# A change to a kernel

A Trainium2 kernel in raw Bass. Each change is traced through the code before it is run; then its result is given, and at the end why.

## The inputs

From the reference program:

~~~python
kernel_name = 'mk_adaln_d1_jaxref_r8_4522d5'
~~~

The reference program's inputs, by name, type and shape:

~~~text
L0_attn_x: float32 [4, 512, 128]
L0_attn_Wq: float32 [128, 128]
L0_attn_bq: float32 [128]
L0_attn_Wk: float32 [128, 128]
L0_attn_bk: float32 [128]
L0_attn_Wv: float32 [128, 128]
L0_attn_bv: float32 [128]
L0_attn_Wo: float32 [128, 128]
L0_attn_bo: float32 [128]
L0_attn_gamma: float32 [128]
L0_attn_beta: float32 [128]
L0_ffn_gate_w: float32 [128, 8]
L0_ffn_gate_b: float32 [8]
L0_ffn_w1: float32 [8, 128, 512]
L0_ffn_b1: float32 [8, 512]
L0_ffn_w2: float32 [8, 512, 128]
L0_ffn_b2: float32 [8, 128]
L0_ffn_ln_g: float32 [128]
L0_ffn_ln_b: float32 [128]
L0_c: float32 [4, 128]
L0_wmod: float32 [128, 768]
~~~

## The kernel

This version passes the check below. Parts that the changes do not touch are left out, as marked.

~~~python
import math
from contextlib import ExitStack
import concourse.bass as bass
from concourse import mybir
F32 = mybir.dt.float32
F32R = mybir.dt.float32r
ALU = mybir.AluOpType
ACT = mybir.ActivationFunctionType
AX = mybir.AxisListType
P = 128
EPS = 1e-5
TEMP = 0.9
# ... lines 13 to 15 left out
def build(nc, x, wq, bq, wk, bk, wv, bv, wo, bo, gamma, beta, gate_w, gate_b, w1, b1, w2, b2,
          ln_g, ln_b, c, wmod, out):
    B, T, C = x.shape
    H, DH = 16, C // 16
    E, _, F = w1.shape
    TT = T // P
    NT = B * TT
    QUADS = H // 4
    FC = F // P
    N = B * T
    assert C == P and T == 512 and DH == 8 and FC == 4
# ... lines 27 to 32 left out
    ONE = 1
# ... lines 34 to 43 left out
    UNITS = [[(h, 0, 0)] for h in range(4)] + [[(h, 3, 0), (h, 1, 128)] for h in range(4)] + [
        [(0, 2, 0), (2, 2, 256)], [(1, 2, 0), (3, 2, 256)]]
    NU = len(UNITS)
    PLACE = {(h, ch): u * 512 + col for u, parts in enumerate(UNITS) for h, ch, col in parts}
    NS = NU // 2
    PV_ORDER = [(0, 1), (1, 3), (3, 3), (2, 4)]
    STEPS = QUADS * NFILL
    assert NU == NFILL
    BANKS = [s % 3 for s in range(STEPS - 1)]
# ... lines 53 to 55 left out
    q_rows = nc.dram_tensor("q_rows", [B, H, Q_ROWS, T], F32)
    k_rows = nc.dram_tensor("k_rows", [B, H, K_ROWS, T], F32)
# ... lines 58 to 62 left out
    def row(v):
        return v.rearrange("(o n) -> o n", o=1).to_broadcast([P, v.shape[0]])
    with ExitStack() as whole:
        def sem(name):
            return whole.enter_context(nc.semaphore(name))
        def shared(name, shape, dt=F32):
            return whole.enter_context(nc.sbuf_tensor(name, shape, dt))
        xs = shared("xs", [P, NT, C])
        ident = shared("ident", [P, P])
        cols = shared("cols", [P, NROWS])
        half_neg = shared("half_neg", [P, NT])
        gate_out = shared("gate_out", [P, B, C])
        bias_out = shared("bias_out", [P, B, C])
        h2_hi = shared("h2_hi", [P, N], F32R)
        h2_lo = shared("h2_lo", [P, N], F32R)
        logits = shared("logits", [P, NT, E])
        gate_b_all = shared("gate_b_all", [P, E])
# ... lines 80 to 87 stand in the diff
                eng.wait_ge(go, 1)
            eng.wait_ge(sem_, value)
        with ExitStack() as ctx:
            def sb(name, shape, dt=F32):
                return ctx.enter_context(nc.sbuf_tensor(name, shape, dt))
            def ps(name, shape):
                return ctx.enter_context(nc.psum_tensor(name, shape, F32))
            mask = sb("mask", [P, T])
# ... lines 96 to 107 stand in the diff
            stats = sb("stats", [P, TT, 6])
            mv = sb("mv", [P, TT, 2])
            vare = sb("vare", [P, TT])
            rstd = sb("rstd", [P, TT])
            norm = sb("norm", [P, TT, C])
            hT = sb("hT", [P, T])
            q_out = sb("q_out", [P, 2, T], F32R)
            k_out = sb("k_out", [P, 2, T], F32R)
            v_all = sb("v_all", [P, B, TT, C])
            v_pad = sb("v_pad", [P, TT, H, 32])
            qa = sb("qa", [P, 2, 4, T], F32R)
            ka = sb("ka", [P, 2, T], F32R)
            qb = sb("qb", [P, QUADS, 4, T], F32R)
            kb = sb("kb", [P, QUADS, T], F32R)
            junk = sb("junk", [P, 2, T])
            maxes = sb("maxes", [P, H * TT])
            max_out = sb("max_out", [4 * TT, QUADS, 2, P], F32R)
# ... lines 125 to 136 stand in the diff
            O = ps("O", [P, 512])
            M = ps("M", [P, 512])
            KV = S[:, 1:3, :]
            FIRST_BANKS = 4
            def fill_bank(b, q, f):
                if isinstance(b, int) and b == 0:
# ... lines 143 to 148 stand in the diff
            ident_set, consts_set, mask_set = map(sem, ("ident_set", "consts_set", "mask_set"))
            tail_set, qa_zero, qb_zero = map(sem, ("tail_set", "qa_zero", "qb_zero"))
            cols_ps, cols_set = sem("cols_ps"), sem("cols_set")
            sil_exp, sil_step = sem("sil_exp"), sem("sil_step")
            mod_ps, gmid_ps, gout_ps, modc_set, clamped, modrow_set = map(sem, ("mod_ps", "gmid_ps", "gout_ps", "modc_set", "clamped", "modrow_set"))
            x_stat, x_aggr, x_var, x_rstd, x_norm = map(sem, ("x_stat", "x_aggr", "x_var", "x_rstd", "x_norm"))
            xT_ps, hT_set, q_ps, k_ps, v_ps = map(sem, ("xT_ps", "hT_set", "q_ps", "k_ps", "v_ps"))
            q_hi, q_lo, k_hi, k_lo, v_set, qk_saved = map(sem, ("q_hi", "q_lo", "k_hi", "k_lo", "v_set", "qk_saved"))
            a_in = [sem(f"a_in{s}") for s in range(2)]
            b_in = [sem(f"b_in{q}") for q in range(QUADS)]
            fill_ps, rowmax, maxT_ps, max_hi, max_lo, max_saved = map(sem, ("fill_ps", "rowmax", "maxT_ps", "max_hi", "max_lo", "max_saved"))
            vpad_set, unit_ps, exps, masked, pv_ps, o_out = map(sem, ("vpad_set", "unit_ps", "exps", "masked", "pv_ps", "o_out"))
            oT1_ps, rec_set, onorm_set, oT2_ps, oT_set, y_ps, y_set = map(sem, ("oT1_ps", "rec_set", "onorm_set", "oT2_ps", "oT_set", "y_ps", "y_set"))
            y_stat, y_aggr, y_var, y_rstd, y_norm, y_gated, xb_set, x1_set = map(sem, ("y_stat", "y_aggr", "y_var", "y_rstd", "y_norm", "y_gated", "xb_set", "x1_set"))
            r_stat, r_aggr, r_var, r_rstd, r_norm, rT_ps = map(sem, ("r_stat", "r_aggr", "r_var", "r_rstd", "r_norm", "rT_ps"))
            h2hi_set, h2_set, h2lo_set, lg_ps, lg_set = map(sem, ("h2hi_set", "h2_set", "h2lo_set", "lg_ps", "lg_set"))
            from_one = (x_in, hT_set, q_lo, k_lo, v_set, v_ps, qk_saved, x_norm, xT_ps,
                        exps, h2hi_set, h2_set, lg_set, o_out, oT1_ps, pv_ps, y_ps, oT2_ps, lg_ps, max_saved)
            block = ctx.enter_context(nc.Block())
            @block.sync
            def _(sp):
                sp.wait_ge(go, 1)
                def load_x(b):
                    if b > 0:
                        sp.wait_ge(x_in, ONE + 16 * b)
                    sp.dma_start(xs[:, TT * b:TT * (b + 1), :], x_v[:, TT * b:TT * (b + 1), :]).then_inc(x_in, 16)
# ... lines 175 to 179 left out
                sp.dma_start(wmods[:], wmod).then_inc(mod_in, 16)
# ... lines 181 to 188 left out
                def save(b):
                    for done, src, dst, piece in ((q_lo, q_out, q_rows, Q_PIECE), (k_lo, k_out, k_rows, K_PIECE)):
# ... lines 191 to 195 left out
                def load_a(b, q):
                    if not (isinstance(b, int) and b == 0 and q < 2):
# ... lines 198 to 202 left out
                def load_b(b, nxt, q):
                    if not (isinstance(b, int) and b == 0):
                        wait_apart(sp, unit_ps, NU * (QUADS * (b - 1) + q + 1))
# ... lines 206 to 208 left out
                    elif nxt is not None:
                        load_a(nxt, q + 2 - QUADS)
                    if isinstance(b, int) and b == 0 and q + 2 < B:
                        save(q + 2)
                    wait_apart(sp, max_lo, QUADS * b + q + 1)
# ... lines 214 to 235 left out
                sp.dma_start(w1_raw[:], w1_v[:, 0:2, :]).then_inc(w_in, 16)
                sp.dma_start(w2_raw[:], w2_v[:, 0:2, :, :]).then_inc(w_in, 16)
# ... lines 238 to 243 left out
            def _(pool):
                pool.memset(ident[:], 0.0).then_inc(ident_set, 1)
# ... lines 246 to 251 left out
                pool.memset(half_neg[:], -0.5).then_inc(consts_set, 1)
# ... lines 253 to 257 left out
                def inv_sqrt(var, done, b):
                    pool.wait_ge(var, b + 1)
                    pool.tensor_tensor(rstd[:], vare[:], half_neg[:, 0:TT], ALU.pow).then_inc(done, 1)
# ... lines 261 to 268 left out
                def select(b, q, u):
                    wait_apart(pool, exps, ONE + NU * (QUADS * b + q) + 2 * u + 2)
# ... lines 271 to 281 left out
                def residual(b):
                    pool.tensor_tensor(xs[:, ds(TT * b, TT), :], xs[:, ds(TT * b, TT), :],
                                       bias_mid[:, ds(b), :].to_broadcast([P, TT, C]), ALU.add).then_inc(xb_set, 1)
# ... lines 285 to 305 left out
            def _(pe):
# ... lines 307 to 309 left out
                pe.transpose(M[:, 0:NROWS], rows[:], ident[0:NROWS, 0:NROWS]).then_inc(cols_ps, 1)
                pe.wait_ge(sil_step, 4)
                pe.wait_ge(mod_in, 16)
                for n, j in enumerate((0, 1, 3, 4)):
                    mm = pe.matmul(O[:, n * B:(n + 1) * B], wmods[:, j * C:(j + 1) * C], silu[:], start=True, stop=True)
                mm.then_inc(mod_ps, 1)
# ... lines 316 to 318 left out
                def turn_x(b):
                    pe.wait_ge(x_norm, ONE + TT * b + TT)
                    pe.wait_ge(hT_set, ONE + b)
                    if b >= 3:
                        pe.wait_ge(max_lo, b - 2)
                    for t in range(TT):
                        mm = pe.transpose(M[:, t * P:(t + 1) * P], norm[:, t, :], ident[:])
                    mm.then_inc(xT_ps, 1)
# ... lines 327 to 332 left out
                def project_v(b):
                    pe.wait_ge(v_set, ONE + b)
                    for t in range(TT):
                        mm = pe.matmul(KV[:, 1, t * C:(t + 1) * C], hT[:, t * P:(t + 1) * P], wvs[:], start=True, stop=True)
                    mm.then_inc(v_ps, 1)
                def rowmax_fill(b, q, f):
                    if f == 0:
                        pe.wait_ge(a_in[q % 2], 80 * (2 * b + q // 2 + 1))
                    if isinstance(b, int) and b == 0:
# ... lines 342 to 349 left out
                    for head, tile, col in FILLS[f]:
                        mm = pe.matmul(fill_bank(b, q, f)[:, col:col + P * (tile + 1)], qa[:, q % 2, head, tile * P:(tile + 1) * P],
                                       ka[:, q % 2, 0:P * (tile + 1)], start=True, stop=True, skip_group_check=True)
                    mm.then_inc(fill_ps, 1)
                def max_turn(b, q):
                    pe.wait_ge(rowmax, NMAX * (QUADS * b + q + 1))
                    pe.wait_ge(max_lo, QUADS * b + q)
                    if isinstance(b, int) and b == 0:
                        pe.wait_ge(hT_set, ONE + min(q + 3, B))
                    elif not (isinstance(b, int) and b == 1):
# ... lines 360 to 362 left out
                        elif q == 1:
                            pe.wait_ge(y_set, ended + 1)
                        elif q == 2:
                            pe.wait_ge(h2_set, ONE + ended + 1)
                        else:
                            pe.wait_ge(lg_set, ONE + ended + 1)
                    pe.transpose(M[0:4 * TT, 0:P], maxes[:, 4 * TT * q:4 * TT * (q + 1)], ident[:]).then_inc(maxT_ps, 1)
                def scores(b, q, u):
                    if u == 0:
                        pe.wait_ge(b_in[q], 80 * (b + 1))
                    before = USED_BY[NU * q + u]
                    if not (isinstance(b, int) and b == 0 and before < 0):
                        pe.wait_ge(exps, ONE + NU * QUADS * b + before + 1)
                    for head, ch, col in UNITS[u]:
                        mm = pe.matmul(S[:, BANKS[NU * q + u], col:col + T - P * ch], kb[:, q, ch * P:(ch + 1) * P],
                                       qb[:, q, head, ch * P:T], start=True, stop=True, skip_group_check=True)
                    mm.then_inc(unit_ps, 1)
                def values(b, q, n):
# ... lines 381 to 386 left out
                    for j in range(4):
                        at = PLACE[j, ch]
                        mm = pe.matmul(O[32 * j:32 * j + 32, ch * P:T], v_pad[:, ch, 4 * q + j, :],
                                       probs[:, q % 2, at:at + T - P * ch], start=(n == 0), stop=(n == TT - 1),
                                       tile_position=(0, 32 * j), skip_group_check=True)
                    if n == TT - 1:
                        mm.then_inc(pv_ps, 1)
# ... lines 394 to 411 stand in the diff
                    pe.wait_ge(oT_set, b + 1)
                    if nxt is not None:
                        pe.wait_ge(max_lo, QUADS * nxt + 1)
                    for t in range(TT):
                        pe.matmul(M[:, t * C:(t + 1) * C], oT[:, t * P:(t + 1) * P], wos[:], start=True, stop=False)
                        mm = pe.matmul(M[:, t * C:(t + 1) * C], ones_row[:], bo_all[0:1, :], start=False, stop=True)
                    mm.then_inc(y_ps, 1)
                def end_turn_x(b, nxt):
                    if nxt is not None:
                        pe.wait_ge(max_lo, QUADS * nxt + 2)
                    for t in range(TT):
                        pe.wait_ge(r_norm, TT * b + t + 1)
                        mm = pe.transpose(M[:, t * P:(t + 1) * P], norm[:, t, :], ident[:])
                    mm.then_inc(rT_ps, 1)
                def end_logits(b, nxt):
                    pe.wait_ge(h2_set, ONE + b + 1)
                    if nxt is not None:
                        pe.wait_ge(max_lo, QUADS * nxt + 3)
                    for t in range(TT):
                        mm = pe.matmul(M[:, t * E:(t + 1) * E], h2[:, t * P:(t + 1) * P], gws[:], start=True, stop=True)
                    mm.then_inc(lg_ps, 1)
                def end_step(b, s, nxt):
                    if s in (6, 8, 10, 12):
                        end_heads(b, s // 2 - 3, nxt)
                    elif s == 14:
                        end_turn(b)
                    elif s == 18:
                        end_project(b, nxt)
                    elif s == 30:
                        end_turn_x(b, nxt)
                    elif s == 36:
# ... lines 443 to 464 left out
                for j, bank, done in ((2, gate_banks[0], gmid_ps), (5, gate_banks[1], gout_ps)):
                    for b in range(B):
                        mm = pe.matmul(bank[:, b * C:(b + 1) * C], silu_wide[:, b, :], wmods[:, j * C:(j + 1) * C],
                                       start=True, stop=True)
                    mm.then_inc(done, 1)
# ... lines 470 to 498 left out
            def _(act):
                act.wait_ge(go, 1)
                act.wait_ge(cols_ps, 1)
                act.activation(cols[:], M[:, 0:NROWS], ACT.Copy).then_inc(cols_set, 1)
                act.wait_ge(cols_set, 1)
                act.activation(sil[:, 0, :], cols[:, ROW_C:ROW_C + B], ACT.Exp, scale=-1.0).then_inc(sil_exp, 1)
                with act.Fori(0, B) as b:
# ... lines 506 to 508 left out
                    act.activation(hT[:], M[:], ACT.Identity, scale=modc[:, 1, ds(b)], bias=modc[:, 0, ds(b)]).then_inc(hT_set, 1)
                    act.wait_ge(qk_saved, ONE + 96 * b)
                    act.wait_ge(q_ps, b + 1)
                    act.activation(q_out[:, 0, :], O[:], ACT.Identity, bias=cols[:, ROW_BQ:ROW_BQ + 1]).then_inc(q_hi, 1)
                    act.wait_ge(k_ps, b + 1)
                    act.activation(k_out[:, 0, :], KV[:, 0, :], ACT.Identity, bias=cols[:, ROW_BK:ROW_BK + 1]).then_inc(k_hi, 1)
                def o_copy(b, q):
# ... lines 516 to 518 left out
                    act.activation(o_spread[:, q, :], O[:], ACT.Copy).then_inc(o_out, 1)
# ... lines 520 to 523 left out
                def end_turn(b):
                    act.wait_ge(oT2_ps, ONE + b + 1)
                    act.wait_ge(y_ps, ONE + b)
                    act.activation(oT[:], M[:], ACT.Copy).then_inc(oT_set, 1)
                def end_project(b):
                    act.wait_ge(y_ps, ONE + b + 1)
                    act.activation(ys[:], M[:].rearrange("p (t c) -> p t c", c=C), ACT.Copy).then_inc(y_set, 1)
                def end_h2(b):
                    wait_apart(act, rT_ps, b + 1)
                    act.activation(h2_hi[:, ds(T * b, T)], M[:], ACT.Identity, scale=modc[:, 3, ds(b)],
                                   bias=modc[:, 2, ds(b)]).then_inc(h2hi_set, 1)
                    wait_apart(act, lg_ps, ONE + b)
                    act.activation(h2[:], M[:], ACT.Identity, scale=modc[:, 3, ds(b)], bias=modc[:, 2, ds(b)]).then_inc(h2_set, 1)
                def body(b, prev):
                    for q in range(QUADS):
                        if q >= 1:
                            act.wait_ge(pv_ps, ONE + QUADS * b + q - 1)
                        for u in range(NU):
                            act.wait_ge(unit_ps, NU * (QUADS * b + q) + u + 1)
                            act.activation(probs[:, q % 2, u * 512:(u + 1) * 512], S[:, BANKS[NU * q + u], :],
                                           ACT.Exp, scale=SCALE).then_inc(exps, 1)
# ... lines 545 to 568 left out
            def _(dve):
                dve.wait_ge(go, 1)
                dve.memset(k_tail[:, 0:2 * T], 1.0).then_inc(tail_set, 1)
                dve.memset(k_tail[:, 2 * T:], 0.0).then_inc(tail_set, 1)
                def layer_stats(src, stat, aggr, var, b):
                    for t in range(TT):
                        dve.bn_stats(stats[:, t, :], src(t)).then_inc(stat, 1)
                    for t in range(TT):
                        wait_apart(dve, stat, TT * b + t + 1)
                        dve.bn_aggr(mv[:, t, :], stats[:, t, :]).then_inc(aggr, 1)
                    dve.wait_ge(aggr, TT * b + TT)
                    dve.tensor_scalar(vare[:], mv[:, :, 1], EPS, None, ALU.add).then_inc(var, 1)
                def normalise(src, dst, rs, done, b):
                    dve.wait_ge(rs, b + 1)
                    for t in range(TT):
                        dve.tensor_scalar(dst[:, t, :], src(t), mv[:, t, 0:1], rstd[:, t:t + 1],
                                          ALU.subtract, ALU.mult).then_inc(done, 1)
                def tile_of_x(b):
                    return lambda t: xs[:, ds(TT * b + t), :].rearrange("p o c -> p (o c)")
# ... lines 588 to 591 left out
                def project_low(b):
                    dve.wait_ge(q_hi, b + 1)
                    dve.scalar_tensor_tensor(out=q_out[:, 1, :], in0=O[:], scalar=cols[:, ROW_BQ:ROW_BQ + 1],
                                             in1=q_out[:, 0, :].bitcast(F32), op0=ALU.add, op1=ALU.subtract).then_inc(q_lo, 1)
                    dve.wait_ge(k_hi, b + 1)
                    dve.scalar_tensor_tensor(out=k_out[:, 1, :], in0=KV[:, 0, :], scalar=cols[:, ROW_BK:ROW_BK + 1],
                                             in1=k_out[:, 0, :].bitcast(F32), op0=ALU.add, op1=ALU.subtract).then_inc(k_lo, 1)
                def project_value(b):
                    dve.wait_ge(v_ps, ONE + b + 1)
                    dve.wait_ge(bcast_in, 80)
                    dve.tensor_tensor(v_all[:, b, :, :], KV[:, 1, :].rearrange("p (t c) -> p t c", c=C),
                                      bv_all[:].unsqueeze(1).to_broadcast([P, TT, C]), ALU.add).then_inc(v_set, 1)
# ... lines 604 to 608 left out
                dve.tensor_scalar(sil[:, 1, :], sil[:, 0, :], 1.0, None, ALU.add).then_inc(sil_step, 1)
# ... lines 610 to 612 left out
                dve.tensor_tensor(silu[:], cols[:, ROW_C:ROW_C + B], sil[:, 2, :], ALU.mult).then_inc(sil_step, 1)
                dve.wait_ge(sil_step, 3)
                dve.tensor_copy(silu_wide[:], silu[:].unsqueeze(2).to_broadcast([P, B, P])).then_inc(sil_step, 1)
# ... lines 616 to 619 left out
                dve.tensor_scalar(modc[:, 1:4:2, :], mods[:, 1:4:2, :], 1.0, None, ALU.add).then_inc(modc_set, 1)
# ... lines 621 to 626 left out
                for n, (done, bank, wt, bs, g_dst, b_dst) in enumerate((
                        (gmid_ps, gate_banks[0], gam_all, bet_all, gate_mid, bias_mid),
                        (gout_ps, gate_banks[1], lng_all, lnb_all, gate_out, bias_out))):
                    g = bank.rearrange("p (b c) -> p b c", c=C)
                    dve.wait_ge(done, 1)
                    twice, sign, size, signed = (clamp[:, 4 * n + k] for k in range(4))
                    dve.tensor_scalar(twice, g, 0.0, 2.0, ALU.is_ge, ALU.mult).then_inc(clamped, 1)
                    dve.wait_ge(clamped, 4 * n + 1)
                    dve.tensor_scalar(sign, twice, -1.0, None, ALU.add).then_inc(clamped, 1)
                    dve.scalar_tensor_tensor(out=size, in0=twice, scalar=-1.0, in1=g, op0=ALU.add, op1=ALU.mult).then_inc(clamped, 1)
                    dve.wait_ge(clamped, 4 * n + 3)
                    dve.scalar_tensor_tensor(out=signed, in0=size, scalar=0.25, in1=sign, op0=ALU.max, op1=ALU.mult).then_inc(clamped, 1)
                    dve.wait_ge(clamped, 4 * n + 4)
                    dve.tensor_tensor(g_dst[:], signed, wt[:].unsqueeze(1).to_broadcast([P, B, C]), ALU.mult).then_inc(modrow_set, 1)
                    dve.tensor_tensor(b_dst[:], signed, bs[:].unsqueeze(1).to_broadcast([P, B, C]), ALU.mult).then_inc(modrow_set, 1)
                project_low(1)
                project_value(1)
                def max_fill(b, q, f):
                    wait_apart(dve, fill_ps, NFILL * (QUADS * b + q) + f + 1)
                    k = AFTER[f] - len(FILLS[f])
                    for n, (head, tile, col) in enumerate(FILLS[f]):
                        if not (isinstance(b, int) and b == 0 and q == 0 and k + n < 2):
# ... lines 649 to 651 left out
                        dve.tensor_tensor_reduce(out=junk[:, (k + n) % 2, 0:width], in0=fill_bank(b, q, f)[:, col:col + width],
                                                 in1=mask[:, T - width:T], scale=1.0, scalar=LOWEST, op0=ALU.add,
                                                 op1=ALU.max, accum_out=maxes[:, at:at + 1]).then_inc(rowmax, 1)
                def max_split(b, q):
                    dve.wait_ge(maxT_ps, QUADS * b + q + 1)
                    dve.wait_ge(max_saved, ONE + 32 * QUADS * b)
                    turned = M[0:4 * TT, 0:P]
                    dve.tensor_scalar(max_out[:, q, 0, :], turned, -1.0, None, ALU.mult).then_inc(max_hi, 1)
                    dve.wait_ge(max_hi, QUADS * b + q + 1)
                    dve.scalar_tensor_tensor(out=max_out[:, q, 1, :], in0=turned, scalar=-1.0, in1=max_out[:, q, 0, :].bitcast(F32),
# ... lines 662 to 668 stand in the diff
                    dve.tensor_tensor(o_norm[:, t, :].rearrange("p (h i) -> p h i", i=DH), o[:, :, 0:DH],
                                      rec[:, t, :].unsqueeze(2).to_broadcast([P, H, DH]), ALU.mult).then_inc(onorm_set, 1)
                def end_stats_y(b):
                    wait_apart(dve, y_set, b + 1)
                    layer_stats(lambda t: ys[:, t, :], y_stat, y_aggr, y_var, b)
                def end_gate_y(b):
                    for t in range(TT):
                        dve.scalar_tensor_tensor(out=ys[:, t, :], in0=ys[:, t, :], scalar=mv[:, t, 0:1],
                                                 in1=gate_mid[:, ds(b), :].rearrange("p o c -> p (o c)"),
                                                 op0=ALU.subtract, op1=ALU.mult).then_inc(y_gated, 1)
                def end_residual(b):
                    wait_apart(dve, y_rstd, b + 1)
                    wait_apart(dve, xb_set, b + 1)
                    for t in range(TT):
                        wait_apart(dve, y_gated, TT * b + t + 1)
                        dve.scalar_tensor_tensor(out=tile_of_x(b)(t), in0=ys[:, t, :], scalar=rstd[:, t:t + 1],
                                                 in1=tile_of_x(b)(t), op0=ALU.mult, op1=ALU.add).then_inc(x1_set, 1)
# ... lines 686 to 690 left out
                def end_h2_low(b):
                    dve.wait_ge(h2_set, ONE + b + 1)
                    dve.tensor_tensor(h2_lo[:, ds(T * b, T)], h2[:], h2_hi[:, ds(T * b, T)].bitcast(F32), ALU.subtract).then_inc(h2lo_set, 1)
                def end_logits(b):
                    dve.wait_ge(lg_ps, ONE + b + 1)
                    dve.tensor_tensor(logits[:, ds(TT * b, TT), :], M[:, 0:TT * E].rearrange("p (t e) -> p t e", e=E),
                                      gate_b_all[:].unsqueeze(1).to_broadcast([P, TT, E]), ALU.add).then_inc(lg_set, 1)
                END_STEPS = {19: end_stats_y, 20: end_gate_y, 22: end_residual, 24: end_stats_x,
                             28: end_norm_x, 32: end_h2_low, 37: end_logits}
                def end_step(b, s):
                    if s in (7, 9, 11, 13):
                        end_divide(b, s // 2 - 3)
                    elif s in END_STEPS:
# ... lines 704 to 726 left out
                        if f == 3 and 0 < q < B - 1:
                            project_value(q + 1)
                max_split(0, QUADS - 1)
                dve.wait_ge(modrow_set, 4)
                dve.wait_ge(late_in, 80)
                body(0, None, 1)
# ... lines 733 to 738 stand in the diff
            def sb(name, shape, dt=F32):
                return ctx.enter_context(nc.sbuf_tensor(name, shape, dt))
            def ps(name, shape):
                return ctx.enter_context(nc.psum_tensor(name, shape, F32))
            HALF = N // 2
# ... lines 744 to 751 stand in the diff
            act_hi = sb("act_hi", [P, SLOTS, HALF], F32R)
            act_lo = sb("act_lo", [P, SLOTS, HALF], F32R)
            gate_row = sb("gate_row", [P, 2, N])
            gated = sb("gated", [P, 2, HALF])
            acc = sb("acc", [P, N])
            order = sb("order", [P, E])
            euler = sb("euler", [P, NT])
            top = sb("top", [P, 9, NT])
            pick = sb("pick", [P, 6, NT, E])
            gates = sb("gates", [P, NT, E])
# ... lines 762 to 781 stand in the diff
                sp.wait_ge(gT_set, 1)
                sp.dma_start(gates_dram[:].rearrange("e (t p) -> t e p", p=P), gates_turned[:]).then_inc(gates_saved, 16)
                sp.wait_ge(gates_saved, 16)
                def load_row(e, slot):
                    sp.dma_start(gate_row[:, slot, :], gates_dram[ds(e)].to_broadcast([P, N])).then_inc(row_in[slot], 16)
                for slot in range(2):
                    load_row(slot, slot)
                sp.dma_start(gatesT[:], gates_dram[:]).then_inc(gatesT_in, 16)
                with sp.Fori(0, E // 2 - 1) as i:
                    sp.wait_ge(w_lo, 4 * i + 4)
                    sp.dma_start(w1_raw[:], w1_v[:, ds(2 * i + 2, 2), :]).then_inc(w_in, 16)
                    sp.dma_start(w2_raw[:], w2_v[:, ds(2 * i + 2, 2), :, :]).then_inc(w_in, 16)
# ... lines 794 to 796 left out
                for b in range(B):
                    sp.wait_ge(f_out, TT * (b + 1))
                    sp.dma_start(out_v[:, b * TT:(b + 1) * TT, :], outs[:, b]).then_inc(stored, 16)
                sp.wait_ge(stored, 16 * B)
            @block.gpsimd
            def _(pool):
# ... lines 803 to 807 left out
                pool.tensor_tensor(top[:, 5], euler[:], top[:, 4], ALU.pow).then_inc(below_exp, 1)
                for b in range(B):
                    v = xs[:, b * TT:(b + 1) * TT, :]
                    pool.tensor_tensor(v, v, bias_out[:, b:b + 1, :].to_broadcast([P, TT, C]), ALU.add).then_inc(xo_set, 1)
                def add(e, half):
                    pool.wait_ge(gate_done, 2 * e + half + 1)
                    if not (isinstance(e, int) and e == 0):
                        pool.wait_ge(acc_done, 2 * e + half - 1)
                    a = acc[:, half * HALF:(half + 1) * HALF]
                    if isinstance(e, int) and e == 0:
                        pool.tensor_copy(a, gated[:, half, :]).then_inc(acc_done, 1)
                    else:
                        pool.tensor_tensor(a, a, gated[:, half, :], ALU.add).then_inc(acc_done, 1)
                add(0, 0)
                add(0, 1)
                with pool.Fori(1, E - 1) as e:
                    add(e, 0)
# ... lines 825 to 831 stand in the diff
                    e, half, k = u // UE, u // FC % 2, u % FC
                    if u % UE == 0:
                        pe.wait_ge(w_lo, 4 * i + 2 * e + 1)
                    if isinstance(i, int) and i == 0:
                        if u >= 2:
                            pe.wait_ge(gelu_hi, u - 1)
                    else:
                        pe.wait_ge(gelu_hi, 2 * UE * i + u - 1)
                    for tb in range(2):
                        cols_ = slice(half * HALF + tb * 512, half * HALF + (tb + 1) * 512)
                        for n, (w, h) in enumerate(((w1_hi, h2_hi), (w1_hi, h2_lo), (w1_lo, h2_hi))):
                            mm = pe.matmul(H1[:, u % 2, tb * 512:(tb + 1) * 512], w[:, e, k * P:(k + 1) * P], h[:, cols_],
                                           start=(n == 0), stop=(n == 2))
                    mm.then_inc(h_ps, 1)
                def second(i, u):
                    e, half, k = u // UE, u // FC % 2, u % FC
                    pe.wait_ge(lo_set, 2 * UE * i + u + 1)
                    if u % UE == 0:
                        pe.wait_ge(w_lo, 4 * i + 2 * e + 2)
                    if k == 0:
                        done = 2 * e + half - 1
                        if not (isinstance(i, int) and 4 * i + done <= 0):
                            pe.wait_ge(gate_done, 4 * i + done)
                    for tb in range(2):
                        for n, (w, h) in enumerate(((w2_hi, act_hi), (w2_hi, act_lo), (w2_lo, act_hi))):
                            mm = pe.matmul(Y[:, half, tb * 512:(tb + 1) * 512], w[:, e, k, :],
                                           h[:, u % SLOTS, tb * 512:(tb + 1) * 512],
                                           start=(k == 0 and n == 0), stop=(k == FC - 1 and n == 2), skip_group_check=True)
                    mm.then_inc(mm2, 1)
                for u in range(LAG):
                    first(0, u)
                for u in range(2 * UE):
                    if u == FC - 1:
                        pe.wait_ge(gates_set, 1)
                        pe.transpose(Y[:, 1, 0:P], gates[:].rearrange("p t e -> p (t e)"), ident[:]).then_inc(gT_ps, 1)
# ... lines 867 to 869 left out
                    first(u // (2 * UE) if u + LAG < 2 * UE else 1, (u + LAG) % (2 * UE))
                with pe.Fori(1, E // 2 - 1) as i:
                    for u in range(2 * UE):
                        second(i, u)
                        first(i if u + LAG < 2 * UE else i + 1, (u + LAG) % (2 * UE))
                last = E // 2 - 1
                def turn_out(b):
# ... lines 877 to 881 left out
                    for t in range(TT):
                        o = Y[:, b // 2, (b % 2) * 512 + t * P:(b % 2) * 512 + (t + 1) * P]
                        at = (b * TT + t) * P
                        pe.matmul(o, acc[:, at:at + P], ident[:], start=True, stop=False)
                        pe.matmul(o, gated[:, b // 2, at - (b // 2) * HALF:at - (b // 2) * HALF + P], ident[:], start=False, stop=False)
                        mm = pe.matmul(o, gatesT[:, at:at + P], b2_rows[:], start=False, stop=True)
                    mm.then_inc(outT_ps, 1)
                for u in range(2 * UE):
                    second(last, u)
                    if u + LAG < 2 * UE:
                        first(last, u + LAG)
                    if u == 2 * UE - 2:
# ... lines 894 to 898 left out
            def _(act):
                def gelu(i, u):
                    e, half, k = u // UE, u // FC % 2, u % FC
                    n = 2 * UE * i + u
                    bias = cols[:, ds(2 * FC * i + FC * e + k)]
                    wait_apart(act, h_ps, n + 1)
                    if not (isinstance(i, int) and n < 2):
                        wait_apart(act, lo_set, n - 1)
                    act.activation(act_full[:, u % 2, :], H1[:, u % 2, :], ACT.Gelu, bias=bias).then_inc(gelu_full, 1)
                    if not (isinstance(i, int) and n < SLOTS):
                        wait_apart(act, mm2, n - SLOTS + 1)
                    act.activation(act_hi[:, u % SLOTS, :], H1[:, u % 2, :], ACT.Gelu, bias=bias).then_inc(gelu_hi, 1)
                for u in range(2 * UE):
                    gelu(0, u)
# ... lines 913 to 918 stand in the diff
                    if e == 0:
# ... lines 920 to 928 stand in the diff
                count = 0
                def then(ins):
                    nonlocal count
                    count += 1
                    ins.then_inc(step, 1)
                    dve.wait_ge(step, count)
                def wide(v):
                    return v.unsqueeze(2).to_broadcast([P, NT, E])
# ... lines 937 to 939 left out
                def chosen(src, n, sel):
                    then(dve.tensor_tensor(tmp, src, wide(top[:, n]), ALU.is_ge))
                    then(dve.tensor_tensor(tmp, tmp, order[:].unsqueeze(1).to_broadcast([P, NT, E]), ALU.mult))
                    then(dve.tensor_reduce(top[:, n + 1], tmp, AX.X, ALU.max))
                    then(dve.tensor_tensor(sel, tmp, wide(top[:, n + 1]), ALU.is_ge))
                def gates_first():
                    then(dve.tensor_scalar(lg, logits[:], 1.0 / TEMP, None, ALU.mult))
                    then(dve.tensor_reduce(first_, lg, AX.X, ALU.max))
                    dve.wait_ge(order_set, E)
                    chosen(lg, 0, sel1)
                    then(dve.scalar_tensor_tensor(out=rest, in0=sel1, scalar=LOWEST, in1=lg, op0=ALU.mult, op1=ALU.add))
                    then(dve.tensor_reduce(second_, rest, AX.X, ALU.max))
                    dve.tensor_tensor(below, second_, first_, ALU.subtract).then_inc(below_set, 1)
                def gates_second():
                    chosen(rest, 2, sel2)
                def gates_shares():
                    dve.wait_ge(below_exp, 1)
                    then(dve.tensor_scalar(total, weight, 1.0, None, ALU.add))
                    then(dve.reciprocal(share1, total))
                    dve.tensor_tensor(gate1, sel1, wide(share1), ALU.mult)
                    then(dve.tensor_tensor(share2, weight, share1, ALU.mult))
                    then(dve.tensor_tensor(tmp, sel2, wide(share2), ALU.mult))
                    dve.tensor_tensor(gates[:], gate1, tmp, ALU.add).then_inc(gates_set, 1)
                def gates_out():
                    dve.wait_ge(gT_ps, 1)
                    dve.tensor_copy(gates_turned[:], Y[:, 1, 0:P]).then_inc(gT_set, 1)
                def low(i, u):
                    n = 2 * UE * i + u
                    dve.wait_ge(gelu_hi, n + 1)
                    dve.wait_ge(gelu_full, n + 1)
                    if not (isinstance(i, int) and n < SLOTS):
                        dve.wait_ge(mm2, n - SLOTS + 1)
                    dve.tensor_tensor(act_lo[:, u % SLOTS, :], act_full[:, u % 2, :], act_hi[:, u % SLOTS, :].bitcast(F32),
                                      ALU.subtract).then_inc(lo_set, 1)
                def gate(i, g):
                    e, half = g // 2, g % 2
                    dve.wait_ge(mm2, 2 * UE * i + FC * (g + 1))
                    if half == 0:
                        dve.wait_ge(row_in[e], 16 * (i + 1))
                    if not (isinstance(i, int) and i == 0 and e == 0):
                        dve.wait_ge(acc_done, 4 * i + g - 1)
                    dve.tensor_tensor(gated[:, half, :], Y[:, half, :], gate_row[:, e, half * HALF:(half + 1) * HALF],
                                      ALU.mult).then_inc(gate_done, 1)
                def pair(i, first_pair=False, last_pair=False):
                    for u in range(2 * UE):
                        if u == (5 if first_pair else 2):
                            split(i, 1)
                        if u == 11 and not last_pair:
                            split(i + 1, 0)
                        if first_pair and u < 3:
# ... lines 990 to 999 stand in the diff
                        if u == LAG and not first_pair:
                            gate(i - 1, 3)
                def gate_batch(b):
                    dve.wait_ge(mm2, 2 * UE * (E // 2) - (FC if b < 2 else 0))
                    if b == 0:
                        dve.wait_ge(row_in[1], 16 * (E // 2))
                    if b % 2 == 0:
                        dve.wait_ge(acc_done, 2 * E - 3 + b // 2)
                    half, at = b // 2, (b % 2) * 512
                    dve.tensor_tensor(gated[:, half, at:at + 512], Y[:, half, at:at + 512],
                                      gate_row[:, 1, b * 512:(b + 1) * 512], ALU.mult).then_inc(gate_done, 1)
                split(0, 0)
                pair(0, first_pair=True)
# ... lines 1013 to 1047 stand in the diff
def kernel(**inputs):
    import numpy as np
    import concourse.bacc as bacc
    from concourse.bass_utils import run_bass_kernel_spmd
    nc = bacc.Bacc("TRN2", target_bir_lowering=False, num_devices=1)
    arrays, args = {}, []
# ... lines 1054 to 1062 left out
~~~

## The check

Each version is built for the chip and then run in the instruction-level simulator with its race detector on. The run must end, and the outputs must be finite and agree with the reference within bounds. A version can fail by a data race, a semaphore race, a deadlock, NaN or inf, wrong values, a read of memory that it has not written, or a refusal by the build. The simulator fills memory that was never written with NaN and refuses most reads of bytes that still belong to an earlier tile. The race detector takes semaphore waits and drains, with what follows from them, as order. Queue order serves between TensorE's matmuls and transposes, except in the row-tile case below; on another engine it does not order a compute instruction's write after an earlier compute instruction's read, whatever the distance. It also counts as data races, when nothing orders them, two engines on one PSUM bank and 32-partition quadrant, reads included; two matmuls from different row tiles of one tiling mode into one bank and quadrant; and two Pool instructions in which different Q7 cores both read or both write the same 16 partitions, the cores being counted from each operand's start partition. A wait on an engine's compute instruction covers its earlier compute instructions. Most reads of SBUF or PSUM bytes last written under another tensor's name are refused, padding included.

## Change 1, to the kernel above

~~~diff
--- before.py
+++ after.py
@@ -80,8 +80,11 @@
         w1_raw = shared("w1_raw", [P, 2, F])
         w2_raw = shared("w2_raw", [P, 2, FC, C])
         b2_rows = shared("b2_rows", [E, C])
+        w1_hi = shared("w1_hi", [P, 2, F], F32R)
+        w1_lo = shared("w1_lo", [P, 2, F], F32R)
         w_in = sem("w_in")
         go = sem("go")
+        w_hi, w_lo = sem("w_hi"), sem("w_lo")
         def wait_apart(eng, sem_, value):
             if not isinstance(value, int):
                 value = eng.to_reg(value)
@@ -96,12 +99,10 @@
             rows = sb("rows", [NROWS, P])
             wqs, wks, wvs, wos = (sb(n, [P, C]) for n in ("wqs", "wks", "wvs", "wos"))
             gws = sb("gws", [P, E])
-            wmods = sb("wmods", [P, 6 * C])
             bv_all, bo_all, gam_all, bet_all, lng_all, lnb_all = (
                 sb(n, [P, C]) for n in ("bv_all", "bo_all", "gam_all", "bet_all", "lng_all", "lnb_all"))
             sil = sb("sil", [P, 3, B])
             silu = sb("silu", [P, B])
-            silu_wide = sb("silu_wide", [P, B, P])
             modc = sb("modc", [P, 4, B])
             gate_mid = sb("gate_mid", [P, B, C])
             bias_mid = sb("bias_mid", [P, B, C])
@@ -125,12 +126,13 @@
             probs = sb("probs", [P, 2, NU * 512])
             clamp = probs[:, 0, 0:8 * B * C].rearrange("p (n b c) -> p n b c", b=B, c=C)
             o_spread = sb("o_spread", [P, QUADS, T])
+            wmods = probs[:, 0, 8 * B * C:(8 * B + 6) * C]
+            silu_wide = probs[:, 1, 8 * T:8 * T + B * P].rearrange("p (b c) -> p b c", b=B)
+            ys, o_norm = (q_out[:, n, :].bitcast(F32).rearrange("p (t c) -> p t c", t=TT) for n in range(2))
             k_tail = probs[0:B * H, 1, 0:(K_ROWS - MAX_ROW) * T]
             ones_row = sb("ones_row", [1, P])
             rec = sb("rec", [P, TT, H])
-            o_norm = sb("o_norm", [P, TT, C])
             oT = sb("oT", [P, T])
-            ys = sb("ys", [P, TT, C])
             h2 = sb("h2", [P, T])
             S = ps("S", [P, 3, 512])
             X = ps("X", [P, 3, 512])
@@ -143,6 +145,10 @@
                     n = (NFILL * q + f) % FIRST_BANKS
                     return X[:, n, :] if n < 3 else S[:, 0, :]
                 return X[:, BANKS[NFILL * q + f], :]
+            def head_bank(b, t):
+                if isinstance(b, int) and b == B - 1:
+                    return (X[:, 0, :], X[:, 1, :], X[:, 2, :], S[:, 0, :])[t]
+                return M[:]
             gate_banks = (S[:, 0, :], X[:, 2, :])
             rows_in, mod_in, proj_in, bcast_in, late_in = map(sem, ("rows_in", "mod_in", "proj_in", "bcast_in", "late_in"))
             x_in, tail_saved = sem("x_in"), sem("tail_saved")
@@ -394,18 +400,21 @@
                 def end_heads(b, t, nxt):
                     if t == 0:
                         pe.wait_ge(o_out, ONE + QUADS * b + QUADS)
-                        if isinstance(b, int) and b == B - 1:
-                            pe.wait_ge(lg_set, ONE + b)
-                        else:
-                            pe.wait_ge(max_lo, QUADS * (b + 2))
+                    if isinstance(b, int) and b == B - 1:
+                        if t == 3:
+                            pe.wait_ge(exps, ONE + NU * QUADS * B)
+                    elif t == 0:
+                        pe.wait_ge(max_lo, QUADS * (b + 2))
                     else:
                         pe.wait_ge(onorm_set, TT * b + t)
                     for q in range(QUADS):
-                        mm = pe.transpose(M[:, q * P:(q + 1) * P], o_spread[:, q, t * P:(t + 1) * P], ident[:])
+                        mm = pe.transpose(head_bank(b, t)[:, q * P:(q + 1) * P], o_spread[:, q, t * P:(t + 1) * P], ident[:])
                     mm.then_inc(oT1_ps, 1)
                 def end_turn(b):
-                    pe.wait_ge(onorm_set, TT * b + TT)
-                    for t in range(TT):
+                    if isinstance(b, int) and b == B - 1:
+                        pe.wait_ge(lg_set, ONE + b)
+                    for t in range(TT):
+                        pe.wait_ge(onorm_set, TT * b + (t + 1 if isinstance(b, int) and b == B - 1 else TT))
                         mm = pe.transpose(M[:, t * P:(t + 1) * P], o_norm[:, t, :], ident[:])
                     mm.then_inc(oT2_ps, 1)
                 def end_project(b, nxt):
@@ -662,7 +671,7 @@
                                              op0=ALU.mult, op1=ALU.subtract).then_inc(max_lo, 1)
                 def end_divide(b, t):
                     dve.wait_ge(oT1_ps, ONE + TT * b + t + 1)
-                    o = M[:].rearrange("p (h i) -> p h i", i=32)
+                    o = head_bank(b, t).rearrange("p (h i) -> p h i", i=32)
                     dve.reciprocal(rec[:, t, :], o[:, :, DH]).then_inc(rec_set, 1)
                     dve.wait_ge(rec_set, TT * b + t + 1)
                     dve.wait_ge(oT2_ps, ONE + b)
@@ -733,6 +742,10 @@
                 with dve.Fori(1, B - 1) as b:
                     body(b, b - 1, b + 1)
                 body(B - 1, B - 2, None)
+                dve.wait_ge(w_in, 32)
+                dve.tensor_copy(w1_hi[:, 0, :], w1_raw[:, 0, :]).then_inc(w_hi, 1)
+                dve.wait_ge(w_hi, 1)
+                dve.tensor_tensor(w1_lo[:, 0, :], w1_raw[:, 0, :], w1_hi[:, 0, :].bitcast(F32), ALU.subtract).then_inc(w_lo, 1)
                 for s in range(QUADS * NFILL):
                     end_step(B - 1, s)
         with ExitStack() as ctx:
@@ -744,8 +757,6 @@
             UE = 2 * FC
             LAG = 3
             SLOTS = 4
-            w1_hi = sb("w1_hi", [P, 2, F], F32R)
-            w1_lo = sb("w1_lo", [P, 2, F], F32R)
             w2_hi = sb("w2_hi", [P, 2, FC, C], F32R)
             w2_lo = sb("w2_lo", [P, 2, FC, C], F32R)
             act_full = sb("act_full", [P, 2, HALF])
@@ -762,20 +773,20 @@
             gates_turned = sb("gates_turned", [NT * E, P])
             gatesT = sb("gatesT", [E, N])
             stats = sb("o_stats", [P, TT, 6])
-            mv = sb("o_mv", [P, TT, 2])
-            vare = sb("o_vare", [P, TT])
-            rstd = sb("o_rstd", [P, TT])
+            mv = sb("o_mv", [P, B, TT, 2])
+            neg_mean = sb("o_neg_mean", [P, B, TT])
+            vare = sb("o_vare", [P, B, TT])
+            rstd = sb("o_rstd", [P, B, TT])
             outs = sb("outs", [P, B, TT, C])
             H1 = ps("H1", [P, 2, HALF])
             Y = ps("Y", [P, 2, HALF])
             order_set, step, below_set, below_exp, gates_set = map(sem, ("order_set", "step", "below_set", "below_exp", "gates_set"))
             gT_ps, gT_set, gates_saved, gatesT_in = map(sem, ("gT_ps", "gT_set", "gates_saved", "gatesT_in"))
             row_in = [sem(f"row_in{s}") for s in range(2)]
-            w_hi, w_lo = sem("w_hi"), sem("w_lo")
             h_ps, gelu_full, gelu_hi, lo_set = map(sem, ("h_ps", "gelu_full", "gelu_hi", "lo_set"))
             mm2, gate_done, acc_done = map(sem, ("mm2", "gate_done", "acc_done"))
-            xo_set, outT_ps, f_stat, f_aggr, f_var, f_rstd, f_gated, f_out, stored = map(
-                sem, ("xo_set", "outT_ps", "f_stat", "f_aggr", "f_var", "f_rstd", "f_gated", "f_out", "stored"))
+            xo_set, outT_ps, f_stat, f_aggr, f_mean, f_var, f_rstd, f_centred, f_gated, f_out, stored = map(
+                sem, ("xo_set", "outT_ps", "f_stat", "f_aggr", "f_mean", "f_var", "f_rstd", "f_centred", "f_gated", "f_out", "stored"))
             block = ctx.enter_context(nc.Block())
             @block.sync
             def _(sp):
@@ -825,7 +836,11 @@
                     add(e, 1)
                 for b in range(B):
                     pool.wait_ge(f_var, b + 1)
-                    pool.tensor_tensor(rstd[:], vare[:], half_neg[:, 0:TT], ALU.pow).then_inc(f_rstd, 1)
+                    pool.tensor_tensor(rstd[:, b], vare[:, b], half_neg[:, 0:TT], ALU.pow).then_inc(f_rstd, 1)
+                    if b < B - 1:
+                        pool.wait_ge(f_centred, TT * (b + 1))
+                        pool.tensor_tensor(outs[:, b], outs[:, b], gate_out[:, b:b + 1, :].to_broadcast([P, TT, C]),
+                                           ALU.mult).then_inc(f_gated, TT)
             @block.tensor
             def _(pe):
                 def first(i, u):
@@ -913,6 +928,11 @@
                 with act.Fori(1, E // 2) as i:
                     for u in range(2 * UE):
                         gelu(i, u)
+                for b in range(B - 1):
+                    act.wait_ge(f_mean, b + 1)
+                    for t in range(TT):
+                        act.activation(outs[:, b, t, :], Y[:, b // 2, (b % 2) * 512 + t * C:(b % 2) * 512 + (t + 1) * C],
+                                       ACT.Identity, bias=neg_mean[:, b, t:t + 1]).then_inc(f_centred, 1)
             @block.vector
             def _(dve):
                 def split(i, e):
@@ -920,9 +940,10 @@
                         dve.wait_ge(w_in, 32 * (i + 1))
                     if not (isinstance(i, int) and i == 0):
                         dve.wait_ge(mm2, 2 * UE * (i - 1) + UE * (e + 1))
-                    dve.tensor_copy(w1_hi[:, e, :], w1_raw[:, e, :]).then_inc(w_hi, 1)
-                    dve.wait_ge(w_hi, 4 * i + 2 * e + 1)
-                    dve.tensor_tensor(w1_lo[:, e, :], w1_raw[:, e, :], w1_hi[:, e, :].bitcast(F32), ALU.subtract).then_inc(w_lo, 1)
+                    if not (isinstance(i, int) and i == 0 and e == 0):
+                        dve.tensor_copy(w1_hi[:, e, :], w1_raw[:, e, :]).then_inc(w_hi, 1)
+                        dve.wait_ge(w_hi, 4 * i + 2 * e + 1)
+                        dve.tensor_tensor(w1_lo[:, e, :], w1_raw[:, e, :], w1_hi[:, e, :].bitcast(F32), ALU.subtract).then_inc(w_lo, 1)
                     dve.tensor_copy(w2_hi[:, e], w2_raw[:, e]).then_inc(w_hi, 1)
                     dve.wait_ge(w_hi, 4 * i + 2 * e + 2)
                     dve.tensor_tensor(w2_lo[:, e], w2_raw[:, e], w2_hi[:, e].bitcast(F32), ALU.subtract).then_inc(w_lo, 1)
@@ -990,10 +1011,11 @@
                             (gates_first, gates_second, gates_shares)[u]()
                         if first_pair and u == FC:
                             gates_out()
+                        if last_pair and u == 2 * UE - 1:
+                            gate_batch(0)
                         low(i, u)
                         if u > FC and (u - LAG) % FC == 0:
                             if last_pair and u > LAG + 2 * FC:
-                                gate_batch(0)
                                 gate_batch(1)
                             else:
                                 gate(i, (u - LAG) // FC - 1)
@@ -1013,35 +1035,40 @@
                 with dve.Fori(1, E // 2 - 1) as i:
                     pair(i)
                 pair(E // 2 - 1, last_pair=True)
+                def y_of(b):
+                    return Y[:, b // 2, (b % 2) * 512:(b % 2 + 1) * 512].rearrange("p (t c) -> p t c", c=C)
                 def out_stats(b):
                     dve.wait_ge(outT_ps, b + 1)
                     for t in range(TT):
                         dve.bn_stats(stats[:, t, :], y_of(b)[:, t, :]).then_inc(f_stat, 1)
                     for t in range(TT):
                         dve.wait_ge(f_stat, TT * b + t + 1)
-                        dve.bn_aggr(mv[:, t, :], stats[:, t, :]).then_inc(f_aggr, 1)
+                        dve.bn_aggr(mv[:, b, t, :], stats[:, t, :]).then_inc(f_aggr, 1)
                     dve.wait_ge(f_aggr, TT * b + TT)
-                    dve.tensor_scalar(vare[:], mv[:, :, 1], EPS, None, ALU.add).then_inc(f_var, 1)
-                def y_of(b):
-                    return Y[:, b // 2, (b % 2) * 512:(b % 2 + 1) * 512].rearrange("p (t c) -> p t c", c=C)
-                def out_norm(b):
-                    o = outs[:, b]
-                    for t in range(TT):
-                        dve.scalar_tensor_tensor(out=o[:, t, :], in0=y_of(b)[:, t, :], scalar=mv[:, t, 0:1], in1=gate_out[:, b, :],
-                                                 op0=ALU.subtract, op1=ALU.mult).then_inc(f_gated, 1)
+                    dve.tensor_scalar(vare[:, b], mv[:, b, :, 1], EPS, None, ALU.add).then_inc(f_var, 1)
+                    dve.tensor_scalar(neg_mean[:, b], mv[:, b, :, 0], -1.0, None, ALU.mult).then_inc(f_mean, 1)
+                def out_gate(b):
+                    for t in range(TT):
+                        dve.scalar_tensor_tensor(out=outs[:, b, t, :], in0=y_of(b)[:, t, :], scalar=mv[:, b, t, 0:1],
+                                                 in1=gate_out[:, b, :], op0=ALU.subtract, op1=ALU.mult).then_inc(f_gated, 1)
+                def out_final(b):
                     dve.wait_ge(f_rstd, b + 1)
                     dve.wait_ge(xo_set, b + 1)
                     for t in range(TT):
                         dve.wait_ge(f_gated, TT * b + t + 1)
-                        dve.scalar_tensor_tensor(out=o[:, t, :], in0=o[:, t, :], scalar=rstd[:, t:t + 1], in1=xs[:, b * TT + t, :],
-                                                 op0=ALU.mult, op1=ALU.add).then_inc(f_out, 1)
+                        dve.scalar_tensor_tensor(out=outs[:, b, t, :], in0=outs[:, b, t, :], scalar=rstd[:, b, t:t + 1],
+                                                 in1=xs[:, b * TT + t, :], op0=ALU.mult, op1=ALU.add).then_inc(f_out, 1)
                 out_stats(0)
                 gate_batch(2)
                 gate_batch(3)
-                out_norm(0)
-                for b in range(1, B):
-                    out_stats(b)
-                    out_norm(b)
+                out_stats(1)
+                out_stats(2)
+                out_final(0)
+                out_stats(3)
+                out_final(1)
+                out_gate(3)
+                out_final(2)
+                out_final(3)
 _INS = ["L0_attn_x", "L0_attn_Wq", "L0_attn_bq", "L0_attn_Wk", "L0_attn_bk", "L0_attn_Wv", "L0_attn_bv",
         "L0_attn_Wo", "L0_attn_bo", "L0_attn_gamma", "L0_attn_beta", "L0_ffn_gate_w", "L0_ffn_gate_b",
         "L0_ffn_w1", "L0_ffn_b1", "L0_ffn_w2", "L0_ffn_b2", "L0_ffn_ln_g", "L0_ffn_ln_b", "L0_c", "L0_wmod"]
~~~

### Trace

1. The diff, hunk by hunk.
- `w1_hi`, `w1_lo` become shared (2·512·4 = 4096 bytes each); `w_hi`, `w_lo` are created earlier.
- Own tensors `wmods`, `silu_wide`, `o_norm`, `ys` go. The first two become views of `probs`, the last two bitcast views of `q_out`.
- `head_bank`: the last batch's head transposes go to X banks 0..2 and S bank 0.
- `end_heads`, `end_turn`: waits on `lg_set`, `onorm_set`, `exps` are rearranged; `end_divide` reads `head_bank`.
- DVE makes the first expert's `w1_hi`/`w1_lo` before the last end steps.
- Phase 2: `mv`, `vare`, `rstd` gain a batch dimension; `neg_mean`, `f_mean`, `f_centred` are new.
- Pool multiplies `outs` by `gate_out` for b < 3, raising `f_gated` by TT.
- ACT centres b < 3 from Y.
- `split(0, 0)` skips w1; `gate_batch(0)` moves ahead of `low(last, 15)`.
- The output tail is reordered into `out_stats`, `out_gate`, `out_final`.

2. Views of `probs`. B = 4, C = 128, and NU = 4 + 4 + 2 = 10, so a slot holds 5120 elements. `clamp` takes 0..4095 of slot 0, and `wmods` takes 4096..4863. `silu_wide` takes 4096..4607 of slot 1. `k_tail` ends at (K_ROWS − MAX_ROW)·512; those constants are left out, so its distance from `silu_wide` is not printed. Can ACT's first exponentials overwrite `wmods` while TensorE reads it? Exponential u waits `unit_ps`, raised by a `scores` matmul. The gate matmuls come earlier on the TensorE queue than the scores, and the Trainium skill's TensorE page states that matmuls start and complete in program order. The reads are finished by then.

3. Views of `q_out`. `ys` is slot 0 and `o_norm` slot 1, each 512 elements as [4, 128]; name and bytes remain those of `q_out`. The possible hazard is batch 3's `save` still reading `q_out` when `end_divide(0, 0)` writes. The ACT loop's `act.wait_ge(qk_saved, ONE + 96 * b)` covers saves 0..2 at its last trip. The waits of `load_a` and the body of `save` are left out, so the ordering of save 3 cannot be settled here, and no finding rests on it.

4. `head_bank` for b = 3. Are the X banks still being read by the row maximum? Fills of batch 3 end in the preceding body, and `max_turn` waits `pe.wait_ge(rowmax, NMAX * (QUADS * b + q + 1))`, so DVE is finished with X. S bank 0 is taken at t = 3 after `exps` ≥ 1 + 10·4·4 = 161, which is every exponential. M is taken only in `end_turn`, after `lg_set` ≥ 1 + 3, so batch 2's logits have been read. The per-t waits `onorm_set` ≥ 13, 14, 15, 16 match DVE's four increments. DVE reads X bank t while TensorE writes another bank, so there is no bank conflict.

5. Early w1 split. DVE waits `w_in` ≥ 32, both weight loads. `w_hi` becomes 1 and `w_lo` 1; in `split(0, 0)` the w2 copy makes `w_hi` 2, matching `4 * i + 2 * e + 2` = 2, and `w_lo` becomes 2. TensorE's `first(0, 0)` needs `w_lo` ≥ 1. These counts agree. Space in phase 1 is +8192 − (3072 + 2048 + 2048 + 2048) = −1024 bytes; phase 2 grows by about 256 bytes.

6. `gate_batch(0)` at u = 15. It waits `mm2` ≥ 16·4 − 4 = 60, which is `second(3, 11)`. That needs `lo_set` for low 11 and, from u = 8, `gate_done` ≥ 13, given by `gate(3, 0)` at u = 7. It needs `acc_done` ≥ 13, which is `add(6, 0)`, itself waiting `gate_done` ≥ 13. None needs low 15, so no cycle appears. DVE reads Y half 0 while TensorE's units 12..15 write half 1.

7. Centring on ACT. DVE writes `neg_mean[:, b]` after `f_aggr` ≥ 4b + 4 and raises `f_mean`; ACT waits b + 1. Its bias operand is [P, 1]. Does ACT share a bank with DVE? Batch b has bank b of Y, DVE's statistics reads precede `f_mean`, and `out_gate` touches only batch 3. The four banks keep them apart. `stats` is rewritten by the next `out_stats` only after the previous `f_aggr` wait. ACT writes each `outs[:, b]` before Pool reads it, through `f_centred` ≥ 4(b + 1).

8. `f_gated` has two producers now. Pool, for b = 0, 1, 2: `then_inc(f_gated, TT)`, +4 each. DVE, in `out_gate(3)`: four times `then_inc(f_gated, 1)`. DVE's order is `out_final(0)`, `out_stats(3)`, `out_final(1)`, `out_gate(3)`, `out_final(2)`, `out_final(3)`.
- `out_final(0)` waits 1..4: only Pool b = 0 and later Pool steps can count here, and they are in order. Sound.
- `out_final(1)` waits 5..8: `out_gate(3)` has not been issued, so 8 means Pool b = 0 and 1. Sound.
- `out_gate(3)` adds 4 with no wait on Pool's b = 2 product. The value can go 8 → 12 from DVE alone.
- `out_final(2)` waits `TT * b + t + 1` = 9, 10, 11, 12. These can be met by DVE's four increments or by Pool's +4.

9. Does another wait in `out_final(2)` close that? `f_rstd` ≥ 3 is raised by Pool's `rstd[:, 2]` power, which precedes the wait `f_centred` ≥ 12 and the product of batch 2 on Pool; it covers only earlier work. `xo_set` ≥ 3 concerns the additions to `xs` before the loop. Nothing on DVE waits `f_centred`. So nothing excludes DVE's increments satisfying the wait before Pool has multiplied `outs[:, 2]`.

10. `out_final(3)`: it waits `f_rstd` ≥ 4, raised after Pool's product of batch 2, and `f_gated` 13..16, which needs both producers. That comes too late to protect batch 2.

11. Weighing. The earlier places close, apart from save 3 and `k_tail`, whose lines are left out. The definite fault is the `f_gated` wait at 9..12 in `out_final(2)`, which unordered increments from Pool and DVE can meet on every schedule. A data race on `outs[:, 2]` would be its consequence, and stale values appear only if DVE gets ahead. The forecast is a report on the semaphore itself, with the data race the nearest alternative.

Verdict before the run: it fails with a semaphore race (chance of passing: 5 in 100).

### Result

The version failed with a semaphore race.

~~~text
SemaphoreRace: DVE (I-5881) waits for semaphore $213 f_gated >= 9, which can be met by Pool (I-4262) (incremented it to 12) and also by DVE (I-5874) (incremented it to 13), DVE (I-5875) (incremented it to 14), DVE (I-5876) (incremented it to 15), DVE (I-5877) (incremented it to 16): on hardware the wait may pass after either.
~~~

## Trying a fix

Steps 8 and 9 found this fault: `out_final(2)`'s first wait, `f_gated` >= 9, can be met by Pool's +4 to 12 or by the DVE increments of `out_gate(3)`, reported as 13 to 16. Batch 3 needs its own semaphore; a wait in `out_gate(3)` would lose its independence from Pool.

~~~diff
--- before.py
+++ after.py
@@ -786,4 +786,5 @@
             h_ps, gelu_full, gelu_hi, lo_set = map(sem, ("h_ps", "gelu_full", "gelu_hi", "lo_set"))
             mm2, gate_done, acc_done = map(sem, ("mm2", "gate_done", "acc_done"))
+            f_last = sem("f_last")
             xo_set, outT_ps, f_stat, f_aggr, f_mean, f_var, f_rstd, f_centred, f_gated, f_out, stored = map(
                 sem, ("xo_set", "outT_ps", "f_stat", "f_aggr", "f_mean", "f_var", "f_rstd", "f_centred", "f_gated", "f_out", "stored"))
@@ -1051,10 +1052,13 @@
                     for t in range(TT):
                         dve.scalar_tensor_tensor(out=outs[:, b, t, :], in0=y_of(b)[:, t, :], scalar=mv[:, b, t, 0:1],
-                                                 in1=gate_out[:, b, :], op0=ALU.subtract, op1=ALU.mult).then_inc(f_gated, 1)
+                                                 in1=gate_out[:, b, :], op0=ALU.subtract, op1=ALU.mult).then_inc(f_last, 1)
                 def out_final(b):
                     dve.wait_ge(f_rstd, b + 1)
                     dve.wait_ge(xo_set, b + 1)
                     for t in range(TT):
-                        dve.wait_ge(f_gated, TT * b + t + 1)
+                        if b == B - 1:
+                            dve.wait_ge(f_last, t + 1)
+                        else:
+                            dve.wait_ge(f_gated, TT * b + t + 1)
                         dve.scalar_tensor_tensor(out=outs[:, b, t, :], in0=outs[:, b, t, :], scalar=rstd[:, b, t:t + 1],
                                                  in1=xs[:, b * TT + t, :], op0=ALU.mult, op1=ALU.add).then_inc(f_out, 1)
~~~

After the patch only Pool raises `f_gated`, to 4, 8 and 12, so waits 9 to 12 require the product of batch 2. Only DVE raises `f_last`, to 4, and `out_final(3)` waits 1 to 4. One more semaphore should fit, since the reported number is $213 of the 256 on the core, of which some are reserved. The remaining risk is a second fault hidden behind this one, likely around `q_out` and save 3 or the views of `probs`, whose lines are partly left out. Chance of passing: 85 in 100.

The patched version passed the check.

The pass confirms that separate counts remove the reported race and that one more semaphore fits; no fault appeared around `q_out` or `probs`. It shows nothing of a chip, on which the patched version was not run. The patch cures the fault: `f_gated` counts Pool's products alone and `f_last` batch 3's. It orders `out_final(2)` behind Pool's product of batch 2 and puts no wait before `out_gate(3)`, which may still overlap that product. The change keeps all its parts.

## Why change 1 failed

The rule, from the settled reading of a wait for at least a count: an increment that the wait did not count is safe when ordered after the wait or after the increments that it counted. Before the change DVE alone raised `f_gated`, batch by batch in queue order, so the count named its producer.

A chip could be harmed (not run). The engines run in parallel and are ordered only by semaphores, as the Trainium skill's architecture page states. DVE could read `outs[:, 2]` before Pool has written its product, and write it while Pool still does.

The trace in hindsight. The forecast before the run was right, and steps 8 and 9 decided it. Step 11's "can meet on every schedule" does not mean a wrong pass on every run: in the reported run Pool's increment came before DVE's four, and the detector objects to the possibility. Step 2's distance of `k_tail` and step 3's save of batch 3 rested on left-out lines. The patched version leaves both views alone and passes, which settles those doubts for the simulator.

To carry over. When a change gives a counting semaphore a second producing engine, check for each wait whether an increment it does not count, ordered neither after the wait nor after the increments that it counts, can help to meet the wait in place of a counted one.
